# A change to a kernel

A Trainium2 kernel in raw Bass. Each change is traced through the code before it is run; then its result is given, and at the end why.

## The inputs

From the reference program:

~~~python
kernel_name = 'mk_conv_preact_d2_conv_nchw128_r4_fb5ca2'
~~~

The reference program's inputs, by name, type and shape:

~~~text
x: float32 [2, 32, 64, 64]
L0_conv_offset_w: float32 [8, 32, 3, 3]
L0_conv_offset_b: float32 [8]
L0_conv_weight_w: float32 [4, 32, 3, 3]
L0_conv_weight_b: float32 [4]
L0_conv_proj_w: float32 [32, 32, 1, 1]
L0_conv_bn_gamma: float32 [32]
L0_conv_bn_beta: float32 [32]
L1_conv_w_p: float32 [18, 32, 3, 3]
L1_conv_b_p: float32 [18]
L1_conv_w_m: float32 [9, 32, 3, 3]
L1_conv_b_m: float32 [9]
L1_conv_w_conv: float32 [32, 32, 3, 3]
~~~

## The kernel

This version passes the check below. Parts that the changes do not touch are left out, as marked.

~~~python
from contextlib import ExitStack
from itertools import zip_longest
import concourse.bass as bass
from concourse import mybir
ALU = mybir.AluOpType
ACT = mybir.ActivationFunctionType
F32 = mybir.dt.float32
I32 = mybir.dt.int32
U32 = mybir.dt.uint32
AX_X = mybir.AxisListType.X
P = 128
B, C, H, W = 2, 32, 64, 64
HW = H * W
CORNERS = P // C
WP = W + 2
FLAT = (H + 2) * WP
TT = 4
GPIX = TT * P
GROWS = GPIX // W
GB = HW // GPIX
NG = B * GB
XPARTS = 2
PT = 34
TAB = P * PT
# ... lines 25 to 29 left out
REACH = 2
SIDE = 2 * REACH + 1
WIN = SIDE * SIDE
MARGIN = P
GT = 4
DT = 9 - GT
PAIRS = 10
SPREADS = 3
CONV1 = 3 * 32 + 27
REACH1 = 5
WROWS = 2 * REACH1 + 2
XROWS = H - 1 + WROWS
XTOP = REACH1 - 1
GN_EPS = 1e-5
# ... lines 44 to 64 stand in the diff
        def psum(name, shape):
            return ctx.enter_context(nc.psum_tensor(name, shape, F32))
        def sem(name):
            return ctx.enter_context(nc.semaphore(name))
        table = [[nc.dram_tensor(f"table{l}{b}", [TAB, P], F32, kind="Internal").ap() for b in range(B)]
                 for l in range(2)]
        positions = [nc.dram_tensor(f"positions{b}", [MARGIN + TAB + MARGIN, C], F32, kind="Internal").ap()
                     for b in range(B)]
# ... lines 73 to 93 stand in the diff
        aff = sb("aff", [P, 3, 2])
        trow = sb("trow", [P, PT, P])
        coord = sb("coord", [P, 2, TT * 3 * 9])
# ... lines 97 to 105 left out
        wsoft = sb("wsoft", [P, 3, UT])
        wshift = sb("wshift", [P, 2, 2, UT * 4])
# ... lines 108 to 114 stand in the diff
        far_flag = sb("far_flag", [1, 1], I32)
        off1 = sb("off1", [P, NG])
        off1_top = sb("off1_top", [P, 1])
        off1_flag = sb("off1_flag", [1, 1], I32)
        rhat = sb("rhat", [P, 2, TT * DT, WROWS])
        rdist = sb("rdist", [P, TT * DT, WROWS])
        got_all = sb("got", [P, TT, GT * P])
# ... lines 122 to 127 left out
        wwgt = v_flat[:, 1120:1120 + 2 * UT * WIN].rearrange("p (k t n) -> p k t n", k=2, t=UT)
        rel = v_flat[:, 1520:1520 + 2 * UT * 4]
        wown = v_flat[:, 1584:1584 + UT * 4]
        prow = [sb("prow", [P, PT, C])[:],
                v_flat[:, 1616:1616 + PT * C].rearrange("p (t c) -> p t c", c=C)]
        prod = sb("prod", [P, 2, GT * P])
        anew_got = y0[:].rearrange("p g n -> p (g n)")[:, 0:TT * 9 * P].rearrange("p (t n) -> p t n", t=TT)
# ... lines 135 to 145 stand in the diff
        xcol = [y0[:, b * GB:(b + 1) * GB, :].rearrange("p a n -> p (a n)")[:, 0:XROWS * C] for b in range(B)]
        fin = ysumT[:, :, 0:P]
        fin_anew = ysumT[0:C, 0, :]
        zero = sb("zero", [P, C])
        ps_pair = psum("ps_pair", [P, 2 * GPIX])
        ps_tab = [ps_pair[:, k * GPIX:(k + 1) * GPIX] for k in range(2)]
        ps_raw = psum("ps_raw", [P, GPIX])
# ... lines 153 to 161 left out
        early_in = sem("early_in")
        later_in = sem("later_in")
# ... lines 164 to 166 left out
        slot_taken = sem("slot_taken")
# ... lines 168 to 180 left out
        logit = sem("logit")
        gate = sem("gate")
# ... lines 183 to 189 stand in the diff
        ysumT_copied = [sem(f"ysumT_copied{k}") for k in range(2)]
        y_mm = [sem(f"y_mm{k}") for k in range(2)]
# ... lines 192 to 217 left out
        again = {k: sem(f"again_{k}") for k in (
            "ready", "tab_mm", "tab_copied", "tab_out", "conv_raw", "conv_sb", "conv_mm", "conv_read", "logit",
            "gate", "index", "used", "turned", "ysumT_copied", "y_mm", "y_copied", "step", "taken", "turning")}
        again_arrived = [sem(f"again_arrived{t}") for t in range(TT)]
        anew = {k: sem(f"anew_{k}") for k in (
            "ready", "conv_raw", "conv_sb", "conv_mm", "conv_read", "logit", "gate", "index", "used", "trans",
# ... lines 224 to 235 stand in the diff
            done = sum(len(c) for c in CONVS.values())
            CONVS[kind, i] = [(done + k, bg) for k, bg in enumerate([(0, i)] if kind == "G" else UNITS[i])]
        CONV_OF = {n: (item, bg) for item, convs in CONVS.items() for n, bg in convs}
        def windows_in(m):
            return [n for n in range(NW) if n * STEPS // NW == m]
        def finished_in(m):
            done = [(1, n // TT) for n in windows_in(m) if n % TT == TT - 1]
# ... lines 243 to 248 left out
        GATHER_OPS = ((0, 1, 2, 3, 4), (5, 6, 7, 8, 9), (10, 11, 12, 13), (14,))
        def small_in(m):
            i, t = m // TT + 2, m % TT
            gather = [("G", i, k) for k in GATHER_OPS[t]] if i < NGA else []
            window = []
            for v, at in WEIGHT_STEPS.items():
                if m in at:
                    j, n = at.index(m), len(at)
                    window = [("W", v, k) for k in range(15 * j // n, 15 * (j + 1) // n)]
# ... lines 258 to 276 left out
        def shifted_view(b, g, r0, r1):
            dy, dx = g // 2, g % 2
            v = xn[C * g:C * (g + 1), b, :].rearrange("p (r c) -> p r c", c=WP)
            return v[:, 1 - dy + r0:1 - dy + r1, 1 - dx:1 - dx + W]
        def raw_view(b, g, r0, r1):
            return raw[C * g:C * (g + 1), b, :].rearrange("p (r c) -> p r c", c=W)[:, r0:r1, :]
        def table_view(tab, chunk):
            return tab.rearrange("(p t) w -> p t w", p=P)[:, chunk.start:chunk.stop, :]
# ... lines 285 to 291 stand in the diff
                for e in ("act", "pool", "dve")}
        NT = len(CHUNKS) + 2 * len(PCHUNKS)
        POOL_ADDS = {0: (2, 4, 6), 1: (2, 4)}
        ROWS_IN = {1: [0], 2: [1, 2], 3: [3, 4], 4: [5, 6], 5: [7, 8]}
# ... lines 296 to 298 left out
        def _(sp):
            for b in range(B):
                for h in range(XPARTS):
                    a, z = h * HW // XPARTS, (h + 1) * HW // XPARTS
# ... lines 303 to 310 stand in the diff
                    sp.dma_start(table_view(tab, chunk), rows_of[:, chunk.start:chunk.stop, :]).then_inc(done, 16)
            def load_columns(b):
                sp.wait_ge(tab_out[f"1{b}"], 16 * len(CHUNKS))
                sp.wait_ge(xcol_clear, b + 1)
                for h in range(2):
                    src = bass.AP(table[1][b].tensor, (WP + 1) * P, [[P, W], [WP * P, H], [1, C]])
                    dst = xcol[b][W * h:W * (h + 1), (XTOP + 1) * C:(XTOP + 1 + H) * C]
                    sp.dma_start(dst.rearrange("p (r c) -> p r c", c=C), src).then_inc(xcol_in[b], 16)
            send(table[0][0], trow, CHUNKS, 0, tab_copied, tab_out["00"])
            sp.wait_ge(pads_zero, 3)
            for b in range(B):
                for r in (0, MARGIN + TAB):
                    sp.dma_start(positions[b][r:r + MARGIN, :], zero[:]).then_inc(margin_out, 16)
            for b in range(B):
# ... lines 325 to 343 stand in the diff
            load_columns(0)
            def store(b, i, u):
                sp.wait_ge(out_copied, b * GB + i + 1)
                for t in range(TT):
                    sp.dma_start(out[b].rearrange("c h w -> c (h w)")[:, bass.ds(i * GPIX + t * P, P)],
                                 fin[C * t:C * (t + 1), u, :]).then_inc(stored[u], 16)
            for g, rows in ROWS_IN.items():
# ... lines 351 to 359 left out
            for u in range(2):
                sp.wait_ge(stored[u], 16 * TT * NG // 2)
            with sp.If(is_off(sp)):
                for b in range(B):
                    with sp.Fori(0, GB) as i:
                        sp.wait_ge(anew["out_copied"], b * GB + i + 1)
                        sp.dma_start(out[b].rearrange("c h w -> c (h w)")[:, bass.ds(i * GPIX, GPIX)],
                                     fin_anew).then_inc(anew["stored"], 16)
                sp.wait_ge(anew["stored"], 16 * NG)
        @block.gpsimd
        def _(pool):
            def normalise(l, b):
                pool.wait_ge(affine, AFFINE[l, b])
                for g, r0, r1 in SHARES[l, b]["pool"]:
                    nc.gpsimd.tensor_scalar(shifted_view(b, g, r0, r1), raw_view(b, g, r0, r1),
                                            aff[C * g:C * (g + 1), b, 0:1], aff[C * g:C * (g + 1), b, 1:2],
                                            ALU.mult, ALU.add).then_inc(norm_pool, 1)
                pool.wait_ge(norm_pool, NORM["pool"][l, b])
            def gather(tab, S, slot, t, done, into=got):
                for s in range(S):
                    k = t * S + s
                    pool.indirect_dma_start(into[t][:, s * P:(s + 1) * P], None, tab,
                                            bass.IndirectOffsetOnAxis(ap=idx[:, slot, k:k + 1], axis=0),
                                            ).then_inc(done, 16)
            nc.gpsimd.memset(xn[:, 0, :], 0.0).then_inc(pads_zero, 1)
            nc.gpsimd.memset(xn[:, 1, :], 0.0).then_inc(pads_zero, 1)
# ... lines 386 to 399 stand in the diff
                    with pool.Fori(0, n) as i:
                        pool.wait_ge(again["index"], (i if b == 0 else i + (GB - NGA)) + 1)
                        pool.sem_inc(again["taken"], 1)
                        for t in range(TT):
                            gather(table[0][b], 4, 0, t, again_arrived[t])
# ... lines 405 to 414 left out
            for b in range(B):
                pool.wait_ge(tab_out[f"1{b}"], 16 * len(CHUNKS))
                with pool.Fori(0, GB // 2) as i:
                    for u in range(2):
                        g = b * GB + 2 * i + u
                        pool.wait_ge(index, NGA + g + 1)
                        for t in range(TT):
                            pool.wait_ge(used, (NGA + g) * TT + t + 1)
                            pool.sem_inc(slot_taken, 1)
                            gather(table[1][b], GT, u, t, arrived[1][t])
            with pool.If(is_off(pool)):
                for b in range(B):
                    with pool.Fori(0, GB) as i:
                        pool.wait_ge(anew["index"], b * GB + i + 1)
                        pool.sem_inc(anew["taken"], 1)
                        for t in range(TT):
                            gather(table[1][b], 9, 0, t, anew_arrived[t],
# ... lines 432 to 439 stand in the diff
            def normalise(l, b, part=slice(None)):
                act.wait_ge(pads_zero, 3)
                act.wait_ge(affine, AFFINE[l, b])
                for g, r0, r1 in SHARES[l, b]["act"][part]:
                    nc.scalar.activation(shifted_view(b, g, r0, r1), raw_view(b, g, r0, r1), ACT.Identity,
                                         bias=aff[C * g:C * (g + 1), b, 1:2],
                                         scale=aff[C * g:C * (g + 1), b, 0:1]).then_inc(norm_act, 1)
# ... lines 447 to 454 left out
            def copy_conv(l, n, k, made, copied, n_turned=None, n_spread=None, N=None):
# ... lines 456 to 461 left out
                nc.scalar.activation(conv_out[k][0:N, :], ps_raw[0:N, :], ACT.Identity,
                                     bias=bias[l][0:N, 0:1]).then_inc(copied, 1)
            def exps(slot, n, made, done):
                act.wait_ge(made, n + 1)
                nc.scalar.activation(mod[:, slot, 0:TT * 4], shifted[:, slot, :], ACT.Exp).then_inc(done, 1)
# ... lines 467 to 469 left out
            def copy_y(k, g, folded, n_folded, done):
                act.wait_ge(folded, n_folded)
                nc.scalar.activation(y0[:, bass.ds(g, 1), :].rearrange("p a n -> p (a n)"),
                                     (ps_x[2] if k == 0 else ps_o)[:, :], ACT.Copy).then_inc(done, 1)
            def copy_conv0(n):
                copy_conv(0, n, n % 2, conv_raw, conv_sb, AT[CONV_OF[n - 2][0]] + 1 if n >= 2 else None)
            def exps0(item):
                kind, i = item
                if kind == "G":
# ... lines 479 to 485 stand in the diff
                copy_sums(k, win_summed if k else turned, TT * (i + 1), (window_bank if k else gather_bank)[i % 2],
# ... lines 487 to 495 stand in the diff
            copy_rows(trow, P, CHUNKS[5:], 5, tab_mm, tab_copied)
            exps0(ITEMS[0])
# ... lines 498 to 511 stand in the diff
                        copy_y0(*kj)
                for item in logits_in(m):
                    exps0(item)
                for kj in finished_in(m):
                    copy_sums0(*kj)
                for n in CONV_AT.get(m, []):
# ... lines 518 to 520 left out
            with act.If(is_far(act)):
                act.wait_ge(again["ready"], 1)
                copy_rows(trow, P, CHUNKS, 0, again["tab_mm"], again["tab_copied"])
                for b, a in ((0, NGA), (1, 0)):
                    with act.Fori(a, GB) as i:
                        n = i - NGA if b == 0 else i + (GB - NGA)
                        copy_conv(0, n, 0, again["conv_raw"], again["conv_sb"], N=12)
                        exps(0, n, again["logit"], again["gate"])
                        copy_sums(0, again["turned"], TT * (n + 1), ps_x[0], again["ysumT_copied"])
# ... lines 530 to 536 stand in the diff
                                         scale=aff[:, 2, 0:1]).then_inc(gelu, 1)
            def sigmoids(g, u):
                act.wait_ge(logit, NI + g + 1)
                nc.scalar.activation(mod[:, u, :].rearrange("p (t s) -> p t s", s=9),
                                     coord[:, u, :].rearrange("p (t n) -> p t n", n=27)[:, :, 18:27],
                                     ACT.Sigmoid).then_inc(gate, 1)
# ... lines 543 to 561 left out
            def column_weights(g, u, k):
                act.wait_ge(spread_mm, SPREADS * g + k + 1)
                nc.scalar.activation(chat[u][:, k, :], ps_raw[:, :], ACT.Abs).then_inc(chat_abs, 1)
                act.wait_ge(chat_abs, SPREADS * g + k + 1)
# ... lines 566 to 578 left out
            def group(g, u, more=3, free=None):
                first = isinstance(g, int) and g == 0
                rows = ROWS_IN.get(g, []) if isinstance(g, int) else []
# ... lines 582 to 620 left out
            with act.If(is_off(act)):
                act.wait_ge(anew["ready"], 1)
                act.wait_ge(stored[0], 16 * TT * NG // 2)
                for b in range(B):
                    with act.Fori(b * GB, (b + 1) * GB) as g:
                        copy_conv(1, g, 0, anew["conv_raw"], anew["conv_sb"], N=27)
                        act.wait_ge(anew["logit"], g + 1)
                        nc.scalar.activation(mod[:, 0, :].rearrange("p (t s) -> p t s", s=9),
                                             coord[:, 0, :].rearrange("p (t n) -> p t n", n=27)[:, :, 18:27],
                                             ACT.Sigmoid).then_inc(anew["gate"], 1)
# ... lines 631 to 639 left out
        def _(pe):
# ... lines 641 to 643 left out
            def make_rows(l, b, width, chunks, n0, copied, made, banks=ps_tab):
                for c, chunk in enumerate(chunks):
# ... lines 646 to 648 left out
                    for k, t in enumerate(chunk):
                        dst = banks[n % len(banks)][:, k * width:(k + 1) * width]
                        src = xn[0:width, b, t:t + PT * (P - 1) + 1:PT]
# ... lines 652 to 662 left out
            def convolve_apart(l, b, r, made):
                v = xn[:, b, :].rearrange("p (r c) -> p r c", c=WP)
                for k in range(4):
                    ty, tx = 2 * (k // 2), 2 * (k % 2)
                    m, at = min(32, CONV1 - 32 * k), 32 * k
# ... lines 668 to 681 left out
            def start_conv(l, n, b, g, spreads=0):
                if n >= 1:
                    pe.wait_ge(conv_sb, n)
                if spreads:
                    pe.wait_ge(chat_abs, SPREADS * spreads)
# ... lines 687 to 691 left out
            def turn_item(item):
                m = AT[item]
                if m:
                    pe.wait_ge(conv_read, m)
                for j, (n, _) in enumerate(CONVS[item]):
                    pe.wait_ge(conv_sb, n + 1)
                    for t in range(TT):
                        last = nc.tensor.matmul(ps_conv[0][:, j * TT + t, :], conv_out[n % 2][0:CONV1, t * P:(t + 1) * P],
                                                foldc[0:CONV1, 0:12], start=True, stop=True)
                last.then_inc(conv_mm, 1)
# ... lines 702 to 708 left out
            def sum_windows(n):
# ... lines 710 to 712 left out
                pe.wait_ge(win_used, n + 1)
# ... lines 714 to 718 left out
            def fold_y(k, i):
                pe.wait_ge(ysumT_copied[k], i + 1)
                if i >= 1:
                    pe.wait_ge(y_copied[k], i)
                nc.tensor.matmul((ps_x[2] if k == 0 else ps_o)[:, :], fold[:], ysumT[:, k, :], start=True,
# ... lines 724 to 730 stand in the diff
            turn_item(ITEMS[0])
            make_rows(0, 0, P, CHUNKS[2:], 2, tab_copied, tab_mm)
            start_conv0(1)
# ... lines 734 to 752 stand in the diff
                if t == 0 and i >= 2:
# ... lines 754 to 761 stand in the diff
                    pe.wait_ge(far_in, 1)
                    pe.wait_ge(conv_sb, NG)
# ... lines 764 to 770 stand in the diff
                for b, a in ((0, NGA), (1, 0)):
                    with pe.Fori(a, GB) as i:
                        n = i - NGA if b == 0 else i + (GB - NGA)
                        pe.wait_ge(again["ready"], n + 1)
                        convolve(0, b, i * GROWS, again["conv_raw"])
                        pe.wait_ge(again["conv_sb"], n + 1)
                        pe.sem_inc(again["turning"], 1)
                        turn_conv(0, 0, again["conv_mm"])
                        for t in range(TT):
                            pe.wait_ge(again["used"], n * TT + t + 1)
# ... lines 781 to 784 left out
            def spread_columns(g, k):
                if SPREADS * g + k:
                    pe.wait_ge(chat_abs, SPREADS * g + k)
# ... lines 788 to 791 left out
            def interpolate(tile, pair):
                g, t = tile // TT, tile % TT
                b, n = g // GB, pair_number(g, t, pair)
                if t == 0 and pair == 0:
                    pe.wait_ge(chat_in, SPREADS * (g + 1))
# ... lines 797 to 800 left out
                for h in range(2):
                    at, tap = (t + h, 8) if pair == 2 else (t, GT + 2 * pair + h)
# ... lines 803 to 807 left out
            def turn_samples(tile):
# ... lines 809 to 820 left out
                pe.wait_ge(used, NGA * TT + tile + TT + 1)
# ... lines 822 to 826 left out
            def convolve_samples(g, bank, steps_of, tiles):
                pe.wait_ge(trans_copied, 2 * (TT * g + tiles.stop))
                b = g // GB
                for s in steps_of:
                    for t in tiles:
# ... lines 832 to 838 left out
                        else:
                            at = (g % GB) * GPIX
# ... lines 841 to 861 left out
            for g in range(NG):
# ... lines 863 to 868 left out
                rows = ROWS_IN.get(g, [])
                for t in range(TT):
# ... lines 871 to 880 left out
                    if t == 0 and g + 1 < NG:
                        if g + 2 < NG:
                            pe.wait_ge(conv_sb, NG + g + 3)
                        if rows:
                            pe.wait_ge(tab_copied, NT + len(CHUNKS) + rows[0] + 1)
# ... lines 886 to 890 left out
                    elif t == 2:
                        fill(4, 7)
                        if rows[1:]:
                            pe.wait_ge(chat_abs, SPREADS * (g + 2))
# ... lines 895 to 900 left out
                    elif t == 2 and conv:
                        if rows[1:]:
                            pe.wait_ge(tab_copied, NT + len(CHUNKS) + rows[1] + 1)
# ... lines 904 to 908 left out
                    if g == NG - 2 and t == 2:
                        pe.wait_ge(off_in, 1)
                        pe.wait_ge(chat_abs, SPREADS * NG)
                        nc.tensor.transpose(ps_raw[0:1, 0:P], off1_top[:, 0:1], idn[:]).then_inc(off_turned, 1)
# ... lines 913 to 920 left out
            with pe.If(is_off(pe)):
                for b in range(B):
                    with pe.Fori(b * GB, (b + 1) * GB) as g:
# ... lines 924 to 926 left out
                        pe.sem_inc(anew["taken"], 1)
                        turn_conv(1, 0, anew["conv_mm"])
                        for t in range(TT):
                            pe.wait_ge(anew["used"], g * TT + t + 1)
# ... lines 931 to 946 left out
        def _(dve):
            at = {"step": 0}
# ... lines 949 to 956 left out
            def loop(start, end, steps_each, body):
                first = at["step"]
# ... lines 959 to 964 left out
            def finish_affine(n, col):
# ... lines 966 to 970 left out
                if col == 2:
                    nc.vector.tensor_tensor(aff[:, 2, 1:2], bet[:], aff[:, 2, 1:2], ALU.subtract).then_inc(affine, 1)
                else:
                    nc.vector.tensor_scalar(aff[:, col, 1:2], aff[:, col, 1:2], -1.0, None,
                                            ALU.mult).then_inc(affine, 1)
# ... lines 976 to 980 left out
            def normalise(l, b):
                dve.wait_ge(affine, AFFINE[l, b])
                dve.wait_ge(pads_zero, 3)
                for g, r0, r1 in SHARES[l, b]["dve"]:
                    nc.vector.tensor_scalar(shifted_view(b, g, r0, r1), raw_view(b, g, r0, r1),
                                            aff[C * g:C * (g + 1), b, 0:1], aff[C * g:C * (g + 1), b, 1:2],
                                            ALU.mult, ALU.add).then_inc(norm_dve, 1)
            usual = dict(conv_mm=conv_mm, conv_read=conv_read, logit=logit, gate=gate, index=index)
            def coordinates(l, g, slot, n, on, taps=None):
                D = S_OF[l]
                S = taps or (4, GT)[l]
# ... lines 992 to 1018 left out
            def indices(l, slot, n, on, taps=None):
# ... lines 1020 to 1026 left out
                nc.vector.tensor_tensor(idx[:, slot, 0:N], rowidx[:, 0:N], fl[:, N:2 * N],
                                        ALU.add).then_inc(on["index"], 1)
            def softmax(slot, n, on):
                dve.wait_ge(on["gate"], n + 1)
# ... lines 1031 to 1035 left out
            def corner_weights(l, slot, n, on, taps=None):
                S = taps or (4, GT)[l]
# ... lines 1038 to 1045 left out
                else:
                    dve.wait_ge(on["gate"], n + 1)
# ... lines 1048 to 1071 left out
            def next_places(g, u, k, made):
# ... lines 1073 to 1124 left out
                elif k == 11:
                    dve.wait_ge(index, NGA + g)
# ... lines 1127 to 1132 left out
                elif k == 13:
                    dve.wait_ge(gate, n + 1)
# ... lines 1135 to 1145 left out
                elif k == 15:
                    dve.wait_ge(chain[0], made["row"])
                    nc.vector.tensor_tensor(idx[:, u, 0:N], rowidx[:, 0:N], fl[:, N:2 * N],
                                            ALU.add).then_inc(index, 1)
                elif k == 16:
                    dve.wait_ge(used, (NGA + g) * TT)
# ... lines 1152 to 1156 left out
            def weigh_rows(g, t, u, first, between=lambda k: None):
                tile = g * TT + t
                for pair in pairs_of(t):
# ... lines 1160 to 1166 left out
                    if pair < 2:
                        dst = vprod[:, t % 2].rearrange("p w (d c) -> p d w c", c=C)[:, 2 * pair:2 * pair + 2]
                        hats_of = rhat[:, u, t * DT + 2 * pair:t * DT + 2 * pair + 2, :]
                    else:
                        dst, hats_of = vlast[:], rhat[:, u, t * DT + 4:(t + 1) * DT + 5:DT, :]
                    nc.vector.tensor_tensor(
# ... lines 1173 to 1175 left out
                        hats_of.unsqueeze(3).broadcast_to([P, 2, WROWS, C]), ALU.mult).then_inc(v_read, 1)
# ... lines 1177 to 1179 left out
                nc.vector.tensor_tensor(vprod[:, t % 2, 0:half, :], vprod[:, t % 2, 0:half, :],
                                        vprod[:, t % 2, half:WROWS, :], ALU.add).then_inc(v_added, 1)
                if t % 2 == 0:
                    nc.vector.tensor_tensor(vlast[:, :, 0:half, :], vlast[:, :, 0:half, :],
                                            vlast[:, :, half:WROWS, :], ALU.add).then_inc(v_added, 1)
            def next_gather_places(i, k, made):
# ... lines 1186 to 1226 left out
                elif k == 9:
                    dve.wait_ge(index, i)
# ... lines 1229 to 1234 left out
                elif k == 11:
                    dve.wait_ge(gate, n + 1)
# ... lines 1237 to 1252 left out
                elif k == 15:
                    dve.wait_ge(chain[0], made["row"])
                    nc.vector.tensor_tensor(idx[:, u, 0:N], rowidx[:, 0:N], fl[:, N:2 * N],
                                            ALU.add).then_inc(index, 1)
                elif k == 16:
                    dve.wait_ge(used, TT * i)
# ... lines 1259 to 1263 left out
            def next_window_weights(v, k, made):
# ... lines 1265 to 1268 left out
                around = room[:, v, 0:2 * T].unsqueeze(2).broadcast_to([P, 2 * T, 4])
# ... lines 1270 to 1276 left out
                taps = square.rearrange("p (t s) y x -> p t s (y x)", s=4)
# ... lines 1278 to 1286 left out
                elif k == 2:
                    dve.wait_ge(chain[0], made["top"])
                    nc.vector.tensor_tensor(wshift[:, v % 2, 0, 0:N].rearrange("p (t s) -> p t s", s=4), logits,
                                            top.unsqueeze(2).broadcast_to([P, T, 4]), ALU.subtract).then_inc(logit, 1)
# ... lines 1291 to 1303 left out
                elif k == 6:
                    dve.wait_ge(gate, n + 1)
# ... lines 1306 to 1335 left out
                elif k == 14:
                    if v >= 2:
                        dve.wait_ge(win_used, TT * sum(map(len, UNITS[:v - 1])))
                    dve.wait_ge(chain[0], made["hats"])
                    made["wwgt"] = mark(nc.vector.tensor_tensor(wwgt[:, v % 2, 0:T, :], taps[:, :, 0, :],
                                                                taps[:, :, 1, :], ALU.add))
# ... lines 1342 to 1354 stand in the diff
                    into[:, t % 2, 0:S * P].rearrange("p (n c) -> p n c", c=C),
                    came[:, t, 0:S * P].rearrange("p (n c) -> p n c", c=C),
                    wgt[:, slot, 4 * S * t:4 * S * (t + 1)].unsqueeze(2).broadcast_to([P, 4 * S, C]),
                    ALU.mult).then_inc(done, 1)
# ... lines 1359 to 1361 left out
            nc.vector.memset(far[:], 0.0).then_inc(used, TT)
            for b in range(B):
                for k in range(GB):
                    if k % (GB // XPARTS) == 0:
                        dve.wait_ge(x_in[b][k // (GB // XPARTS)], 16 * CORNERS)
                    last = nc.vector.bn_stats(stats[:, b * GB + k, :], raw[:, b, k * GPIX:(k + 1) * GPIX])
                link(last)
                aggregate(b)
# ... lines 1370 to 1386 stand in the diff
                t = m % TT
                if m >= 2:
                    dve.wait_ge(turned, m - 1)
                weigh(4, t, m // TT % 2, arrived[0][t], 16 * 4 * (m // TT + 1), used)
            made, done = {}, {}
            for m in range(STEPS):
# ... lines 1393 to 1403 left out
                for place, n in enumerate(windows):
                    if unit_of(n)[1] == 0 and n:
                        dve.wait_ge(chain[0], done["wwgt"])
# ... lines 1407 to 1424 left out
            with dve.If(is_far(dve)):
# ... lines 1426 to 1429 left out
                def turn(b, i):
                    n = i - NGA if b == 0 else i + (GB - NGA)
                    places(0, b * GB + i, 0, n, on)
                    for t in range(TT):
                        if t >= 2:
                            dve.wait_ge(again["turned"], TT * n + t - 1)
                        weigh(4, t, 0, again_arrived[t], 16 * 4 * (n + 1), again["used"])
                    dve.wait_ge(again["y_copied"], n + 1)
                    nc.vector.bn_stats(stats[:, bass.ds(b * GB + i, 1), :].rearrange("p a n -> p (a n)"),
                                       y0[:, bass.ds(b * GB + i, 1), :].rearrange("p a n -> p (a n)"),
                                       ).then_inc(again["ready"], 1)
                loop(NGA, GB, 14, lambda i: turn(0, i))
# ... lines 1442 to 1448 stand in the diff
            def add_layer0(b, groups):
                def statistics(k, there, n):
                    dve.wait_ge(there, n)
                    return nc.vector.bn_stats(stats[:, b * GB + k, :], raw[:, b, k * GPIX:(k + 1) * GPIX])
# ... lines 1453 to 1537 left out
def _lay_out(inputs):
    import numpy as np
    f = {k: np.asarray(v) for k, v in inputs.items()}
    def taps(w):
        n = w.shape[0]
        full = np.zeros((n, C, 4, 4), w.dtype)
        full[:, :, :3, :3] = w
        v = full.reshape(n, C, 2, 2, 2, 2)
        return np.ascontiguousarray(v.transpose(3, 5, 1, 2, 4, 0).reshape(P, 4, n))
    ow, ob = f["L0_conv_offset_w"], f["L0_conv_offset_b"]
    conv_w0 = np.concatenate([ow[1::2], ow[0::2], f["L0_conv_weight_w"]], 0)
    conv_w0 = np.concatenate([conv_w0, np.zeros((20, C, 3, 3), np.float32)], 0)
    bias0 = np.concatenate([ob[1::2], ob[0::2], f["L0_conv_weight_b"], np.zeros(CONV1 - 12, np.float32)])[:, None]
    conv_w1 = np.concatenate([f["L1_conv_w_p"], f["L1_conv_w_m"], np.zeros((5, C, 3, 3), np.float32)], 0)
    bias1 = np.concatenate([f["L1_conv_b_p"], f["L1_conv_b_m"], np.zeros(CONV1 - 27, np.float32)])[:, None]
    conv_fold = np.tile(np.eye(32, 27, dtype=np.float32), (CORNERS, 1))
    proj = f["L0_conv_proj_w"][:, :, 0, 0]
    wc = f["L1_conv_w_conv"].reshape(C, C, 9).transpose(1, 2, 0)
    w4 = np.concatenate([wc] * CORNERS, 0)
    p = np.arange(P)
    col = (p % W).astype(np.float32)[:, None]
    grid0 = np.zeros((P, 12), np.float32)
    grid0[:, 0:4] = col
    k = np.arange(9)
    grid1 = np.zeros((P, 27), np.float32)
    grid1[:, 0:9] = (k // 3)[None, :]
    grid1[:, 9:18] = col + (k % 3)[None, :]
    grid2 = grid1.copy()
    grid1[:, GT:9] = REACH1 + (p // W)[:, None]
    columns = np.zeros((P - CONV1, GPIX), np.float32)
    columns[-2], columns[-1] = 1.0, np.arange(GPIX) % W
    spread = np.zeros((P, SPREADS, P), np.float32)
# ... lines 1570 to 1575 left out
    wd = f["L1_conv_w_conv"].reshape(C, C, 9)[:, :, GT:GT + 4].transpose(2, 1, 0).reshape(4 * C, C)
    steps1 = np.broadcast_to(np.arange(WROWS, dtype=np.float32), (P, WROWS))
    t = np.arange(NG * TT)
    rows = (2 * (t % (HW // P))[None, :] + (p // W)[:, None]).astype(np.float32)
    rooms = np.zeros((P, len(UNITS), 2 * UT), np.float32)
    for v, unit in enumerate(UNITS):
        n = TT * len(unit)
# ... lines 1583 to 1596 stand in the diff
    from concourse import mybir as _mybir
    from concourse.bass_utils import run_bass_kernel_spmd as _run
    nc = _bacc.Bacc("TRN2", target_bir_lowering=False, num_devices=1)
    arrays, args = {}, []
    for name, a in _lay_out(inputs).items():
# ... lines 1602 to 1608 left out
~~~

## The check

Each version is built for the chip and then run in the instruction-level simulator with its race detector on. The run must end, and the outputs must be finite and agree with the reference within bounds. A version can fail by a data race, a semaphore race, a deadlock, NaN or inf, wrong values, a read of memory that it has not written, or a refusal by the build. The simulator fills memory that was never written with NaN and refuses most reads of bytes that still belong to an earlier tile.

## Change 1, to the kernel above

~~~diff
--- before.py
+++ after.py
@@ -44,21 +44,31 @@
 BN_EPS = 1e-5
 FAR = float(REACH)
 FAR1 = float(REACH1)
-NGA = 6
+NGA = 5
 STEPS = NGA * TT
-UNITS = [[(0, 6), (0, 7)], [(1, 0), (1, 1)], [(1, 2), (1, 3)], [(1, 4), (1, 5)], [(1, 6), (1, 7)]]
+UNITS = [[(0, 5), (0, 6)], [(0, 7)], [(1, 0), (1, 1)], [(1, 2), (1, 3)], [(1, 4), (1, 5)], [(1, 6), (1, 7)]]
 WGROUPS = [bg for unit in UNITS for bg in unit]
 NW = TT * len(WGROUPS)
 UT = 2 * TT
-ITEMS = [("G", 0), ("W", 0), ("G", 1), ("G", 2), ("W", 1), ("G", 3), ("W", 2), ("G", 4), ("W", 3), ("G", 5), ("W", 4)]
+WLONG = (SIDE + GROWS - 2) * C
+ITEMS = [("G", 0), ("W", 0), ("G", 1), ("G", 2), ("W", 1), ("W", 2), ("G", 3), ("W", 3), ("G", 4), ("W", 4), ("W", 5)]
 NI = len(ITEMS)
-TURN_AT = {0: [("W", 1)], 3: [("G", 3)], 4: [("W", 2)], 7: [("G", 4)], 8: [("W", 3)], 11: [("G", 5)], 13: [("W", 4)]}
-CONV_AT = {1: [7], 2: [8], 3: [9], 5: [10], 6: [11], 7: [12], 9: [13], 10: [14], 11: [15]}
-WEIGHT_STEPS = {1: (1, 2, 3), 2: (5, 6, 7, 8), 3: (9, 10, 11, 12), 4: (14, 15, 16, 17)}
-FAR_AT = 20
-def build(nc, x, conv_w0, conv_w1, bias0, bias1, grid0, grid1, grid2, rows, rooms, steps, steps1, columns,
-          spread, conv_fold, w4, wd, gamma, beta, ident,
-          fold_proj, out):
+EARLY_ITEMS = 4
+TURN_AT = {0: [("W", 1)], 2: [("W", 2)], 3: [("G", 3)], 5: [("W", 3)], 7: [("G", 4)], 8: [("W", 4)], 11: [("W", 5)]}
+CONV_AT = {0: [6], 1: [7], 2: [8], 3: [9], 4: [10], 5: [11], 6: [12], 7: [13], 8: [14], 9: [15]}
+WEIGHT_STEPS = {1: (1, 2), 2: (3, 4), 3: (6, 7, 8), 4: (9, 10, 11), 5: (12, 13, 14, 15)}
+FAR_AT = 16
+EARLY = dict(ident=P, conv_w0=4 * 32, conv_fold=27, grid0=12, rows=NG * TT, rooms=len(UNITS) * 2 * UT, steps=SIDE,
+             bias0=1)
+LATER = dict(fold_proj=P, conv_w1=4 * 32, grid1=27, grid2=27, w4=9 * C, steps1=WROWS, spread=SPREADS * P, wd=C,
+             gamma=1, beta=1, bias1=1)
+def parts(tile, widths):
+    at, views = 0, {}
+    for name, n in widths.items():
+        views[name] = tile[:, at:at + n]
+        at += n
+    return views
+def build(nc, x, early, later, columns, out):
     with ExitStack() as ctx:
         def sb(name, shape, dt=F32):
             return ctx.enter_context(nc.sbuf_tensor(name, shape, dt))
@@ -73,21 +83,24 @@
         raw = sb("raw", [P, B, HW])
         xn = sb("xn", [P, B, FLAT])
         y0 = sb("y0", [P, NG, GPIX])
-        wconv = [sb(f"wconv{l}", [P, 4, 32]) for l in range(2)]
-        bias = [sb(f"bias{l}", [CONV1, 1]) for l in range(2)]
-        foldc = sb("foldc", [P, 27])
+        early_sb = sb("early", [P, sum(EARLY.values())])
+        later_sb = sb("later", [P, sum(LATER.values())])
+        first_of, later_of = parts(early_sb, EARLY), parts(later_sb, LATER)
+        wconv = [v.rearrange("p (k n) -> p k n", k=4) for v in (first_of["conv_w0"], later_of["conv_w1"])]
+        bias = [first_of["bias0"], later_of["bias1"]]
+        foldc = first_of["conv_fold"]
         conv_out = [sb(f"conv_out{k}", [P, GPIX]) for k in range(2)]
-        grid = [sb("grid0", [P, 12]), sb("grid1", [P, 27]), sb("grid2", [P, 27])]
-        rowpos = sb("rowpos", [P, NG * TT])
-        step = sb("step", [P, SIDE])
-        step1 = sb("step1", [P, WROWS])
-        spr = sb("spr", [P, SPREADS, P])
-        w4sb = sb("w4sb", [P, 9, C])
-        wdsb = sb("wdsb", [P, C])
-        gam = sb("gam", [P, 1])
-        bet = sb("bet", [P, 1])
-        idn = sb("idn", [P, P])
-        fold = sb("fold", [P, P])
+        grid = [first_of["grid0"], later_of["grid1"], later_of["grid2"]]
+        rowpos = first_of["rows"]
+        step = first_of["steps"]
+        step1 = later_of["steps1"]
+        spr = later_of["spread"].rearrange("p (k n) -> p k n", k=SPREADS)
+        w4sb = later_of["w4"].rearrange("p (s n) -> p s n", s=9)
+        wdsb = later_of["wd"]
+        gam = later_of["gamma"]
+        bet = later_of["beta"]
+        idn = first_of["ident"]
+        fold = later_of["fold_proj"]
         stats = sb("stats", [P, NG, 6])
         mv = sb("mv", [P, 3, 2])
         std = sb("std", [P, 3])
@@ -108,7 +121,7 @@
         shifted = sb("shifted", [P, 2, TT * 4])
         mod = sb("mod", [P, 2, TT * 9])
         modn = sb("modn", [P, TT * 9])
-        room = sb("room", [P, len(UNITS), 2 * UT])
+        room = first_of["rooms"].rearrange("p (v n) -> p v n", v=len(UNITS))
         far = sb("far", [P, len(UNITS)])
         far1 = sb("far1", [P, 1])
         far_top = sb("far_top", [1, 1])
@@ -135,11 +148,14 @@
         anew_prod = trow[:].rearrange("p t w -> p (t w)")[:, 0:2 * 9 * P].rearrange("p (k n) -> p k n", k=2)
         ysumT = sb("ysumT", [P, 2, GPIX])
         shared = sb("shared", [P, (TT + 2) * WIN * C])
-        window = [shared[:, t * WIN * C:(t + 1) * WIN * C] for t in range(TT)]
-        wprod = [shared[:, (TT + k) * WIN * C:(TT + k + 1) * WIN * C] for k in range(2)]
+        window = [shared[:, k * SIDE * WLONG:(k + 1) * SIDE * WLONG].rearrange("p (y n) -> p y n", y=SIDE)
+                  for k in range(2)]
         sampT = shared[:, 0:9 * GPIX].rearrange("p (s n) -> p s n", s=9)
+        samples1 = sb("samples1", [P, GT + 2, GPIX])
+        samples1_flat = samples1[:].rearrange("p s n -> p (s n)")
+        wprod = [samples1_flat[:, k * WIN * C:(k + 1) * WIN * C] for k in range(2)]
         samples = [shared[:, 0:(GT + 2) * GPIX].rearrange("p (s n) -> p s n", s=GT + 2),
-                   sb("samples1", [P, GT + 2, GPIX])[:]]
+                   samples1[:]]
         y_flat = y0[:].rearrange("p g n -> p (g n)")
         chat = [flat[:, at:at + SPREADS * GPIX].rearrange("p (k n) -> p k n", k=SPREADS)
                 for flat, at in ((shared, (GT + 2) * GPIX), (y_flat, XROWS * C))]
@@ -183,7 +199,7 @@
         index = sem("index")
         arrived = [[sem(f"arrived{l}{t}") for t in range(TT)] for l in range(2)]
         used = sem("used")
-        win_in = [sem(f"win_in{t}") for t in range(TT)]
+        win_in = [sem(f"win_in{k}") for k in range(2)]
         win_used = sem("win_used")
         win_summed = sem("win_summed")
         turned = sem("turned")
@@ -224,12 +240,6 @@
             "trans_copied", "out_mm", "out_copied", "stored", "step", "taken")}
         anew_arrived = [sem(f"anew_arrived{t}") for t in range(TT)]
         block = ctx.enter_context(nc.Block())
-        EARLY = [(idn[:], ident), (wconv[0][:], conv_w0), (bias[0][:], bias0), (grid[0][:], grid0),
-                 (foldc[:], conv_fold), (rowpos[:], rows), (room[:], rooms), (step[:], steps)]
-        LATER = [(fold[:], fold_proj), (wconv[1][:], conv_w1), (bias[1][:], bias1), (grid[1][:], grid1),
-                 (w4sb[:], w4), (grid[2][:], grid2), (step1[:], steps1), (spr[:], spread), (wdsb[:], wd),
-                 (conv_out[0][CONV1:P, :], columns), (conv_out[1][CONV1:P, :], columns)]
-        LATER += [(dst[64 * g:64 * (g + 1), :], src) for g in range(2) for dst, src in ((gam, gamma), (bet, beta))]
         AT = {item: m for m, item in enumerate(ITEMS)}
         CONVS = {}
         for kind, i in ITEMS:
@@ -285,7 +295,7 @@
         SHARES = {(0, 0): {"act": [(0, 0, H), (2, 0, 34)], "pool": [], "dve": [(1, 0, H), (3, 0, H), (2, 34, H)]},
                   (1, 0): {"act": [(0, 0, H), (2, 0, 8)], "pool": [(1, 0, H), (2, 8, 16)],
                            "dve": [(3, 0, H), (2, 16, H)]},
-                  (0, 1): {"act": [(0, 0, H), (1, 0, H)], "pool": [], "dve": [(2, 0, H), (3, 0, H)]},
+                  (0, 1): {"act": [(0, 0, H)], "pool": [], "dve": [(1, 0, H), (2, 0, H), (3, 0, H)]},
                   (1, 1): {"act": [(g, r, r + H // 2) for g in range(CORNERS) for r in (0, H // 2)],
                            "pool": [], "dve": []}}
         NORM = {e: {lb: sum(len(SHARES[other][e]) for other in SHARES if other <= lb) for lb in SHARES}
@@ -303,8 +313,9 @@
                     for g in range(CORNERS):
                         sp.dma_start(raw[C * g:C * (g + 1), b, a:z],
                                      x[b].rearrange("c h w -> c (h w)")[:, a:z]).then_inc(x_in[b][h], 16)
-            for dst, src in LATER:
-                sp.dma_start(dst, src).then_inc(later_in, 16)
+            sp.dma_start(later_sb[:], later).then_inc(later_in, 16)
+            for k in range(2):
+                sp.dma_start(conv_out[k][CONV1:P, :], columns).then_inc(later_in, 16)
             def send(tab, rows_of, chunks, n0, copied, done):
                 for c, chunk in enumerate(chunks):
                     sp.wait_ge(copied, n0 + c + 1)
@@ -325,19 +336,15 @@
                 send(positions[b][MARGIN:MARGIN + TAB, :], prow[b], PCHUNKS, len(CHUNKS) + b * len(PCHUNKS),
                      tab_copied, tab_out[f"positions{b}"])
             sp.wait_ge(margin_out, 64)
-            for n in range(NW):
-                b, g = WGROUPS[n // TT]
-                t = n % TT
-                if n % TT == 0 and (n == 0 or WGROUPS[n // TT - 1][0] != b):
+            for n, (b, g) in enumerate(WGROUPS):
+                if n == 0 or WGROUPS[n - 1][0] != b:
                     sp.wait_ge(tab_out[f"positions{b}"], 16 * len(PCHUNKS))
-                if n >= TT:
-                    sp.wait_ge(win_used, n - TT + 1)
-                for h in range(P // W):
-                    i = (g * TT + t) * (P // W) + h
-                    first = MARGIN + (1 - REACH) * WP + i + 1 - REACH
-                    src = bass.AP(positions[b].tensor, first * C, [[WP * C, W], [WP * C, SIDE], [1, SIDE * C]])
-                    sp.dma_start(window[t][W * h:W * (h + 1), :].rearrange("p (y n) -> p y n", y=SIDE),
-                                 src).then_inc(win_in[t], 16)
+                if n >= 2:
+                    sp.wait_ge(win_used, TT * (n - 1))
+                for h in range(2):
+                    first = MARGIN + (1 - REACH) * WP + g * GROWS + h + 1 - REACH
+                    src = bass.AP(positions[b].tensor, first * C, [[WP * C, W], [WP * C, SIDE], [1, WLONG]])
+                    sp.dma_start(window[n % 2][W * h:W * (h + 1)], src).then_inc(win_in[n % 2], 16)
             with sp.If(is_far(sp)):
                 send(table[0][1], trow, CHUNKS, 0, again["tab_copied"], again["tab_out"])
             send(table[1][0], trow, CHUNKS, NT, tab_copied, tab_out["10"])
@@ -386,14 +393,16 @@
             nc.gpsimd.memset(zero[:], 0.0).then_inc(pads_zero, 1)
             pool.wait_ge(pads_zero, 3)
             pool.wait_ge(tab_out["00"], 16 * len(CHUNKS))
+            def fetch(g, u):
+                pool.wait_ge(index, g + 1)
+                for t in range(TT):
+                    pool.wait_ge(used, g * TT + t + 1)
+                    pool.sem_inc(slot_taken, 1)
+                    gather(table[0][0], 4, u, t, arrived[0][t])
             with pool.Fori(0, NGA // 2) as i:
                 for u in range(2):
-                    g = 2 * i + u
-                    pool.wait_ge(index, g + 1)
-                    for t in range(TT):
-                        pool.wait_ge(used, g * TT + t + 1)
-                        pool.sem_inc(slot_taken, 1)
-                        gather(table[0][0], 4, u, t, arrived[0][t])
+                    fetch(2 * i + u, u)
+            fetch(NGA - 1, (NGA - 1) % 2)
             with pool.If(is_far(pool)):
                 pool.wait_ge(again["tab_out"], 16 * len(CHUNKS))
                 for b, n in ((0, GB - NGA), (1, GB)):
@@ -432,8 +441,7 @@
                                    [anew_got[:, k, :] for k in range(TT)])
         @block.scalar
         def _(act):
-            for dst, src in EARLY:
-                act.dma_start(dst, src).then_inc(early_in, 16)
+            act.dma_start(early_sb[:], early).then_inc(early_in, 16)
             def root(n, col):
                 act.wait_ge(gn_var, n)
                 nc.scalar.activation(std[:, col:col + 1], mv[:, col, 1:2], ACT.Sqrt).then_inc(gn_std, 1)
@@ -479,7 +487,8 @@
                     exps(i % 2, AT[item], logit, gate)
                 else:
                     act.wait_ge(logit, AT[item] + 1)
-                    nc.scalar.activation(wshift[:, i % 2, 1, :], wshift[:, i % 2, 0, :], ACT.Exp).then_inc(gate, 1)
+                    n = 4 * TT * len(UNITS[i])
+                    nc.scalar.activation(wshift[:, i % 2, 1, 0:n], wshift[:, i % 2, 0, 0:n], ACT.Exp).then_inc(gate, 1)
             def copy_sums0(k, i):
                 if i >= 1:
                     act.wait_ge(y_mm[k], i)
@@ -487,9 +496,9 @@
                           ysumT_copied[k])
             def copy_y0(k, i):
                 copy_y(k, y_index(k, i), y_mm[k], i + 1, y_copied[k])
-            act.wait_ge(early_in, 16 * len(EARLY))
             root(1, 0)
             normalise(0, 0)
+            act.wait_ge(early_in, 16)
             copy_conv0(0)
             copy_rows(trow, P, CHUNKS[:5], 0, tab_mm, tab_copied)
             root(2, 1)
@@ -498,14 +507,13 @@
             copy_conv0(1)
             copy_rows(prow[0], C, PCHUNKS, len(CHUNKS), tab_mm, tab_copied)
             copy_conv0(2)
+            copy_conv0(3)
+            copy_conv0(4)
+            exps0(ITEMS[1])
             normalise(0, 1)
-            exps0(ITEMS[1])
+            exps0(ITEMS[2])
             copy_rows(prow[1], C, PCHUNKS, len(CHUNKS) + len(PCHUNKS), tab_mm, tab_copied)
-            copy_conv0(3)
-            exps0(ITEMS[2])
-            copy_conv0(4)
             copy_conv0(5)
-            copy_conv0(6)
             for m in range(STEPS):
                 if m:
                     for kj in finished_in(m - 1):
@@ -530,7 +538,7 @@
                         copy_y(0, b * GB + i, again["y_mm"], n + 1, again["y_copied"])
             root(3, 2)
             act.wait_ge(affine, AFFINE["bn"])
-            act.wait_ge(later_in, 16 * len(LATER))
+            act.wait_ge(later_in, 48)
             def gelus(a, z):
                 for g in range(a, z):
                     nc.scalar.activation(y0[:, g, :], y0[:, g, :], ACT.Gelu, bias=aff[:, 2, 1:2],
@@ -724,7 +732,7 @@
                                  stop=True).then_inc(y_mm[k], 1)
             def start_conv0(n):
                 start_conv(0, n, *CONV_OF[n][1])
-            pe.wait_ge(early_in, 16 * len(EARLY))
+            pe.wait_ge(early_in, 16)
             normalised(0, 0)
             start_conv0(0)
             make_rows(0, 0, P, CHUNKS[:2], 0, tab_copied, tab_mm)
@@ -734,19 +742,22 @@
             make_rows(0, 0, C, PCHUNKS, len(CHUNKS), tab_copied, tab_mm)
             start_conv0(2)
             turn_item(ITEMS[1])
+            start_conv0(3)
+            start_conv0(4)
+            turn_item(ITEMS[2])
             normalised(0, 1)
-            start_conv0(3)
             make_rows(0, 1, C, PCHUNKS, len(CHUNKS) + len(PCHUNKS), tab_copied, tab_mm)
-            turn_item(ITEMS[2])
-            start_conv0(4)
             turn_item(ITEMS[3])
             start_conv0(5)
-            start_conv0(6)
+            pe.wait_ge(later_in, 48)
             pe.wait_ge(tab_copied, NT)
             for m in range(STEPS):
                 i, t = m // TT, m % TT
-                for n in windows_in(m):
+                for k, n in enumerate(windows_in(m)):
                     sum_windows(n)
+                    if k == 0:
+                        for item in TURN_AT.get(m, []):
+                            turn_item(item)
                 if m:
                     for kj in finished_in(m - 1):
                         fold_y(*kj)
@@ -754,8 +765,6 @@
                     pe.wait_ge(ysumT_copied[0], i - 1)
                 pe.wait_ge(used, TT + m + 1)
                 sum_gathers(gather_bank[i % 2], t, turned)
-                for item in TURN_AT.get(m, []):
-                    turn_item(item)
                 for n in CONV_AT.get(m, []):
                     start_conv0(n)
                 if m == FAR_AT + 1:
@@ -764,7 +773,6 @@
                     nc.tensor.transpose(ps_raw[0:1, 0:P], far1[:, 0:1], idn[:]).then_inc(far_turned, 1)
             for kj in finished_in(STEPS - 1):
                 fold_y(*kj)
-            pe.wait_ge(later_in, 16 * len(LATER))
             with pe.If(is_far(pe)):
                 pe.wait_ge(again["ready"], 1)
                 make_rows(0, 1, P, CHUNKS, 0, again["tab_copied"], again["tab_mm"])
@@ -1342,13 +1350,14 @@
             def weigh_window(n):
                 t = n % TT
                 v, at_tile = unit_of(n)
-                dve.wait_ge(win_in[t], 32 * (n // TT + 1))
+                dve.wait_ge(win_in[n // TT % 2], 32 * (n // TT // 2 + 1))
                 if n >= 2:
                     dve.wait_ge(win_summed, n - 1)
-                nc.vector.tensor_tensor(wprod[t % 2].rearrange("p (n c) -> p n c", c=C),
-                                        window[t].rearrange("p (n c) -> p n c", c=C),
-                                        wwgt[:, v % 2, at_tile, :].unsqueeze(2).broadcast_to([P, WIN, C]),
-                                        ALU.mult).then_inc(win_used, 1)
+                nc.vector.tensor_tensor(
+                    wprod[t % 2].rearrange("p (y x c) -> p y x c", y=SIDE, c=C),
+                    window[n // TT % 2][:, :, 2 * t * C:(2 * t + SIDE) * C].rearrange("p y (x c) -> p y x c", c=C),
+                    wwgt[:, v % 2, at_tile, :].rearrange("p (y x) -> p y x", y=SIDE).unsqueeze(3).broadcast_to(
+                        [P, SIDE, SIDE, C]), ALU.mult).then_inc(win_used, 1)
             def weigh(S, t, slot, come, n_come, done, came=got_all, into=prod):
                 dve.wait_ge(come, n_come)
                 nc.vector.tensor_tensor(
@@ -1370,17 +1379,19 @@
                 if b == 0:
                     finish_affine(1, 0)
                     normalise(0, 0)
-            dve.wait_ge(early_in, 16 * len(EARLY))
+            dve.wait_ge(early_in, 16)
             coordinates(0, 0, 0, 0, usual)
             indices(0, 0, 0, usual)
             finish_affine(2, 1)
             corner_weights(0, 0, 0, usual)
-            normalise(0, 1)
             first = {}
-            for k in range(15):
+            for k in range(6):
                 next_window_weights(0, k, first)
             coordinates(0, 1, 1, AT["G", 1], usual)
             indices(0, 1, AT["G", 1], usual)
+            normalise(0, 1)
+            for k in range(6, 15):
+                next_window_weights(0, k, first)
             corner_weights(0, 1, AT["G", 1], usual)
             dve.wait_ge(chain[0], first["wwgt"])
             def weigh_tile(m):
@@ -1442,7 +1453,7 @@
                 loop(0, GB, 14, lambda i: turn(1, i))
                 dve.wait_ge(again["ready"], 2 * GB - NGA + 1)
                 chain[0], at["step"] = dve_step, main
-            dve.wait_ge(later_in, 16 * len(LATER))
+            dve.wait_ge(later_in, 48)
             dve.wait_ge(y_stats, NG)
             aggregate(2)
             finish_affine(3, 2)
@@ -1583,14 +1594,17 @@
         a = (unit[0][0] * GB + unit[0][1]) * TT
         rooms[:, v, 0:n], rooms[:, v, n:2 * n] = H - 1 - col, H - 1 - rows[:, a:a + n]
     steps = np.arange(-REACH, REACH + 1, dtype=np.float32)
-    twice = lambda v: np.ascontiguousarray(np.concatenate([v, v])[:, None])
-    named = dict(x=f["x"], conv_w0=taps(conv_w0), conv_w1=taps(conv_w1), bias0=bias0, bias1=bias1, grid0=grid0,
+    around = lambda v: np.tile(v, CORNERS)[:, None]
+    whole = lambda v: np.concatenate([v, np.zeros((P - len(v), 1), np.float32)])
+    named = dict(conv_w0=taps(conv_w0), conv_w1=taps(conv_w1), bias0=whole(bias0), bias1=whole(bias1), grid0=grid0,
                  grid1=grid1, grid2=grid2, rows=rows, rooms=rooms, steps=np.broadcast_to(steps, (P, SIDE)), steps1=steps1,
-                 columns=columns, spread=spread, conv_fold=conv_fold, w4=w4, wd=wd,
-                 gamma=twice(f["L0_conv_bn_gamma"]), beta=twice(f["L0_conv_bn_beta"]),
+                 spread=spread, conv_fold=conv_fold, w4=w4, wd=wd,
+                 gamma=around(f["L0_conv_bn_gamma"]), beta=around(f["L0_conv_bn_beta"]),
                  ident=np.eye(P, dtype=np.float32),
                  fold_proj=np.tile(proj.T, (CORNERS, CORNERS)))
-    return {k: np.ascontiguousarray(v) for k, v in named.items()}
+    packed = {pack: np.concatenate([named[name].reshape(P, n) for name, n in widths.items()], 1)
+              for pack, widths in (("early", EARLY), ("later", LATER))}
+    return {k: np.ascontiguousarray(v) for k, v in dict(x=f["x"], **packed, columns=columns).items()}
 def kernel(**inputs):
     import numpy as _np
     import concourse.bacc as _bacc
~~~

### Trace

1. Hunks in order.
- Constants: NGA 6→5, STEPS 24→20, six UNITS (unit 1 holds one group), new ITEMS, TURN_AT, CONV_AT, WEIGHT_STEPS, FAR_AT; WLONG = 11*32 = 352; EARLY/LATER widths.
- Constant tiles become views of `early_sb` and `later_sb`.
- `room` becomes a view. `window` becomes two slots of 5*352 = 1760 floats in `shared`; `wprod` moves to `samples1`.
- `win_in` shrinks to two semaphores; the EARLY/LATER lists go.
- SHARES (0,1): corner 1 moves from act to dve.
- SP: one `later` DMA plus two `columns`; window loads per group.
- Pool: `fetch`, two loop trips plus one tail.
- ACT: early DMA, Exp on 0:n, new prelude order.
- PE: `later_in` before the loop, turns after the first window sum.
- DVE: `weigh_window` slices the long window; the prelude is split at k=6.
- Host: packing.

2. Packing. Early is 128+128+27+12+64+96+5+1 = 461 columns, and `_lay_out` concatenates `named[name].reshape(P, n)` over the same dict, so order and offsets agree. conv_w0 is [128,4,32] with 12+20 rows, rooms [128,6,16], w4 [128,9,32], wd [128,32]. bias0 has 123 rows; `whole` pads it to 128. Gamma was doubled on the host and loaded twice; `np.tile(v, CORNERS)` gives the same repetition. The returned order x, early, later, columns is that of `build`'s parameters.

3. Are constants read before they land? One early DMA gives 16, and PE and DVE wait 16 before `start_conv0(0)` and `coordinates(0, 0, ...)`. ACT waits after `normalise(0, 0)`, which reads raw and aff only, and before `copy_conv0(0)`, which reads bias. `later_in` gets 3*16 = 48. PE now waits 48 before the loop, ahead of `fold_y` reading `fold`; DVE and ACT wait before their layer-1 reads. The full count is the number that the Trainium skill's DMA page requires before data may be taken as landed.

4. Window addresses. Old row index: `i = (g * TT + t) * (P // W) + h`, that is 8g+2t+h. New start: `g * GROWS + h` with GROWS = 8, and the slice starts at 2*t*C. For t=3 it is 6*32 to 11*32 = 352, exactly WLONG. Last DRAM row at g=7, h=1: 128-66+57-1 = 118, plus 63*66 + 4*66 + 10 gives 4550, below 4608. First is 61. The margins are zeroed and `margin_out` 64 is waited. Nothing unwritten or out of bounds is read.

5. Window semaphores. Each group adds 32 to `win_in[n % 2]`. DVE at group 0 waits for 32 on slot 0, at group 2 for 64, at group 10 for 192. SP reloads group n after `win_used >= TT * (n - 1)`; for n=2 that is 4, so group 0 is entirely read; for n=10 it is 36, groups 0 to 8. Two groups of one slot are never in flight together, so a partial count cannot satisfy the wrong wait.

6. Operand form. `weigh_window` has [P,5,5,32], three free dims, inputs in SBUF. `weigh_rows` already uses `hats_of.unsqueeze(3).broadcast_to([P, 2, WROWS, C])`, the same rank. The product is written contiguously, 800 floats as before.

7. Does moving `wprod` collide? `samples1` is 3072 floats and wprod needs 1600. Its other name is `samples[1]`, layer 1. Reuse by `wprod[t % 2]` waits `win_summed, n - 1`. Window slots end at 3520, crossing `samples[0]` and `chat[0]` (3072 to 4608), again layer 1; `dve.wait_ge(y_stats, NG)` stands between DVE's last window and layer 1. Some layer-1 writer lines are left out.

8. Conv numbering: G0:0, W0:1-2, G1:3, G2:4, W1:5, W2:6-7, G3:8, W3:9-10, G4:11, W4:12-13, W5:14-15. Sixteen in all. The prelude starts 0-5 and CONV_AT 6-15 at m=0-9. W2 turns at m=2 after conv 7 at m=1; G3 at 3 after 8 at 2; W3 at 5 after 10 at 4; G4 at 7 after 11 at 5; W4 at 8 after 13 at 7; W5 at 11 after 15 at 9. Copies wait for the turn of conv n-2: conv 8 at m=2 needs W2, turned earlier in PE's step 2; conv 14 at m=8 needs W4, likewise. Those close.

9. Can the moved turn deadlock? At m=0 PE sums window 0, then W1 waits `conv_read` 4, G2's read, which DVE makes in its step 0 (k 0-4). DVE's third window there, n=2, waits `win_summed` 1, already given. At m=3 G3 waits for W2's read, in DVE's step 3; windows 7 and 8 need sums 5 and 6 only, and tile m waits `turned, m - 1`. At m=8 W4 waits for G4's read in step 8, the same shape. The lines that raise `conv_read` are left out.

10. Logit and gate in one step? W1 at m=1 and W2 at m=3 run k 0-6, so logit k=2 and gate k=6 share a step. ACT at step 3 first serves finished_in(2): windows 5 and 6, tile 2, none complete, so Exp is not held behind a fold. At step 1, finished_in(0) is empty too.

11. Weights before use: unit 1 done at m=2, first window 8 at 160//44 = 3; unit 2 at 4, window 12 at 5; unit 3 at 8, window 20 at 9; unit 4 at 11, window 28 at 12; unit 5 at 15, window 36 at 16. The guard at k=14 for unit 5 needs 28 uses, already issued by step 12. The `far` maxima end at 13, before FAR_AT 16.

12. One-group unit 1: Exp covers 0:16, exactly the N that k=2 writes, so no unwritten tail is read. T, N and room slices follow the unit's length; `unit_of` is left out.

13. Prelude. DVE's k 0-5 need conv_mm 2; ITEMS[1] turns before `start_conv0(3)`. `coordinates(0, 1, ...)` needs ITEMS[2], turned before `normalised(0, 1)`, so DVE normalising afterwards makes no cycle. ACT's `exps0(ITEMS[1])` follows copies of convs 3 and 4, batch 0, which do not need batch 1's normalising. Then k=6 finds gate 2. NORM is computed from SHARES.

14. Pool: trips give g=0-3, the tail `fetch(4, 0)`; `weigh_tile(16)` uses slot 16//4%2 = 0. Layer 1 reuses slot 0, but only after G4's tiles arrived and were used.

15. Space changes little: rooms grows 64 bytes per partition, `far` by 4. No fault is established. The riskiest access is `wprod` and `window` over layer-1 buffers, closed by `y_stats` and `win_summed`; the remaining doubt is in unseen scratch lines during the split prelude. A pass is forecast.

Verdict before the run: it passes the check (chance of passing: 77 in 100).

### Result

The version passed the check. It also gave the right result on a Trainium2 chip.

## Why change 1 passed

A near version read memory that it had not written, or went out of bounds:

~~~text
RuntimeError: Attempt to read data for sbuf tensor wshift (id: 29) accessed memory that's partially uninitialized
~~~

From that version to this one:

~~~diff
--- before.py
+++ after.py
@@ -488,5 +488,6 @@
                 else:
                     act.wait_ge(logit, AT[item] + 1)
-                    nc.scalar.activation(wshift[:, i % 2, 1, :], wshift[:, i % 2, 0, :], ACT.Exp).then_inc(gate, 1)
+                    n = 4 * TT * len(UNITS[i])
+                    nc.scalar.activation(wshift[:, i % 2, 1, 0:n], wshift[:, i % 2, 0, 0:n], ACT.Exp).then_inc(gate, 1)
             def copy_sums0(k, i):
                 if i >= 1:
~~~

The place that the near version broke is the `("W", 1)` item. The change makes `UNITS[1] = [(0, 7)]`, the only unit with one group. Each `wshift` half holds `UT*4` = 32 floats per partition. Op k == 2 writes `wshift[:, v % 2, 0, 0:N]`; for one group, `rearrange("p (t s) -> p t s", s=4)` over 4 tiles gives N = 16.

`W1` is also the first item in slot 1 (`i % 2`), so floats 16 to 31 of that half had no earlier writer. The version that passes computes `n = 4 * TT * len(UNITS[i])` = 4*4*1 = 16 and takes Exp over `0:n`, exactly the written part.

The near version differs only there. Its Exp read `wshift[:, i % 2, 0, :]`, all 32 floats, and the message names that tensor: "sbuf tensor wshift ... partially uninitialized". In the kernel before the change the same full read was safe because all five units held two groups, so N was 32.

The deciding rule is the check's refusal of a read of unwritten memory; the sizes come from the code. The surplus exponentials lie outside the 16 floats this unit writes; no run of the near version on the chip is shown.

The trace in hindsight. The forecast was right. Step 12 decided it: "Exp covers 0:16, exactly the N that k=2 writes", and it named the unwritten tail that the near version read. Recounted and agreeing are the 461 early columns, the last window row 4550 below 4608, the slot end 3520, the sixteen convolutions and the window steps 3, 5, 9, 12 and 16. Step 7 rested partly on unseen layer-1 writers, step 9 on the lines that raise `conv_read`, and step 12 on `unit_of`. The pass on simulator and chip leaves no sign of a fault in the moved turns, the split prelude or the shared buffers. Step 15 ranked `wprod` and `window` as riskiest; the near version's run points to `wshift` instead.

To carry over. When a change makes one work unit shorter than its buffer, check that every whole-buffer read is cut to the length written, above all at the first use of each alternating slot, where no earlier full unit has filled the tail.
